# Context-gated residual, shared MLP and sixteen-expert routed layer over 2048 tokens

A Trainium2 kernel in raw Bass, and a series of changes to it. Each change is traced through the code, then its result is given.

The kernel runs three stages on 2048 tokens of width 512, with all five engines programmed by hand and ordered against one another only by semaphores. Stage 1 sorts tokens by context into 19 tiles, gathers them, normalizes, applies one of four context matrices before and after a gate, and scatters the rows to `xh`. Stage 2 transposes those rows, runs a shared gated MLP in four blocks of 512 tokens and produces router logits, from which the vector engine builds slot indices and weights. Stage 3 loops over sixteen experts: gpsimd gathers each expert's rows, the tensor engine multiplies, the scalar engine scales by `w_slot`, and gpsimd adds the result into `out` by accumulating DMA. The split operands are held as high and low parts, so those products are three matmuls into the same PSUM bank.

## The inputs

The reference program's inputs, by name, type and shape:

~~~text
x: float32 [4, 512, 512]
itok_BxS_13_99985: int32 [4, 512]
ctx_2048: float32 [4, 512, 512]
g_xattn: float32 [1]
g_ffn: float32 [1]
L0_ffn_input_ids: int32 [4, 256]
L0_ffn_gate_w: float32 [16, 512]
L0_ffn_gate_b: float32 [16]
L0_ffn_W1: float32 [16, 352, 512]
L0_ffn_W3: float32 [16, 352, 512]
L0_ffn_W2: float32 [16, 512, 352]
L0_ffn_Ws1: float32 [352, 512]
L0_ffn_Ws3: float32 [352, 512]
L0_ffn_Ws2: float32 [512, 352]
~~~

## The kernel

This version passes the check below. Parts that the changes do not touch are left out, as marked.

~~~python
import numpy as np
import concourse.bass as bass
from concourse import mybir
from contextlib import ExitStack
F32 = mybir.dt.float32
F32R = mybir.dt.float32r
BF16 = mybir.dt.bfloat16
I32 = mybir.dt.int32
ALU = mybir.AluOpType
ACT = mybir.ActivationFunctionType
AX = mybir.AxisListType
P = 128
TOK, D = 2048, 512
KD = D // P
NJ = TOK // P
E1, VOCAB1 = 4, 25000
NT = NJ + E1 - 1
E2, CAP = 16, 256
I_MLP = 352
NI = 3
IP = NI * P
LOG0 = I_MLP - 2 * P
TB = 4
NB = NJ // TB
BT = TB * P
NA = CAP // P
NQ = E2 * NA
EPS = 1e-5
PAD = TOK
C_ID, C_TRI, C_ONE, C_IOTA = 0, P, 2 * P, 3 * P
C_TOKP, C_TOKJ = 4 * P, 4 * P + NJ
C_KEEP = C_TOKJ + NJ
C_EM = C_KEEP + E2 * NJ
C_SPARE = C_EM + E2
C_END = C_SPARE + NQ
# ... lines 36 to 47 left out
def gated_layer(nc, x, ids, ctx_t, gates, w13, w2, gate_b, const, out):
    stack = ExitStack()
    with stack:
        def sb(name, shape, dt=F32):
            return stack.enter_context(nc.sbuf_tensor(name, shape, dt))
        def sem(name):
            return stack.enter_context(nc.semaphore(name))
        xh = nc.dram_tensor("xh", (TOK, 2 * D), F32).ap()
# ... lines 56 to 58 left out
        PC = KD * IP
        assert PC == NI * D
        SW = 3 * PC
        CX = E1 * KD * D
        slot0 = sb("slot0", [P, 2 * SW], F32R)
        arena = sb("arena", [P, 2 * CX + 4 * KD * P], F32R)
        SLOT = [(slot0[:, 0:SW], slot0[:, SW:2 * SW]),
# ... lines 66 to 70 left out
        A_LO = SW + 2 * PC
        A_HID = A_LO + KD * BT
        A_HI = A_HID + 4 * NI * BT
# ... lines 74 to 116 left out
        def bank(name):
            return stack.enter_context(nc.psum_tensor(name, [P, 512], F32))
# ... lines 119 to 152 left out
        g_idx, add_idx = sem("g_idx"), sem("add_idx")
        g_here = [sem(f"g_here{n}") for n in range(4)]
        g_ps, g_hi, g_lo = sem("g_ps"), sem("g_hi"), sem("g_lo")
        up3_ps, silu3, hid3, hid3_hi, hid3_lo = (sem(n) for n in ("up3_ps", "silu3", "hid3", "hid3_hi", "hid3_lo"))
        y3_ps, y3_ready = sem("y3_ps"), sem("y3_ready")
        added = [sem(f"added{n}") for n in range(2)]
        EARLY = NJ - 2
        block = stack.enter_context(nc.Block())
        def as_f32(ap):
            return ap.bitcast(F32)
        def landed(q, par):
            return 8 * q + 8 * (2 - par)
        def chunks(ap):
            return ap.rearrange("p (k t) -> p k t", k=KD)
        FIRST, LOOP0, LOOP1, LAST = -2, 5, 17, NT + 2
        def stage1(eng, step):
            for t in range(FIRST, LOOP0):
                step(t, t % 2, t)
            with eng.Fori(0, (LOOP1 - LOOP0) // 2) as i:
                step(eng.snap(i * 2 + LOOP0), LOOP0 % 2, None)
                step(eng.snap(i * 2 + (LOOP0 + 1)), (LOOP0 + 1) % 2, None)
            for t in range(LOOP1, LAST):
                step(t, t % 2, t)
        def have(known, k):
            return known is None or 0 <= known + k < NT
        def had(known, k):
            return known is None or (known > FIRST and 0 <= known - 1 + k < NT)
        def stage3(eng, step):
            for e in range(3):
                step(e, e % 2, e)
            with eng.Fori(0, E2 // 2 - 3) as i:
                step(eng.snap(i * 2 + 3), 1, None)
                step(eng.snap(i * 2 + 4), 0, None)
            for e in range(E2 - 3, E2):
                step(e, e % 2, e)
        def ctx_raw(e):
            if e < 2:
                return raw_flat[:, e * KD * D:(e + 1) * KD * D]
            return (ht if e == 2 else xh_sb)[:, :, :].rearrange("p a d -> p (a d)")
        def piece(ap, c):
            return ap[:, c * PC:(c + 1) * PC]
        @block.sync
        def _(sp):
            def load(s, c, known=True):
                if not (known and isinstance(s, int) and s == 0):
                    sp.wait_ge(w_lo[c], s)
                src = (w13[bass.ds(s, 1), :, c, :] if c < 2 else w2[bass.ds(s, 1), :, :])
                sp.dma_start(raw[:, c, :], src.rearrange("a p n -> (a p) n")).then_inc(raw_here[c], 16)
            sp.dma_start(tok_i[:, :], ids).then_inc(in_ids, 16)
            sp.dma_start(cst[:, :], const).then_inc(in_const, 16)
            sp.dma_start(gate_in[:, :], gates).then_inc(in_gates, 16)
            sp.dma_start(bias_b[:, :], gate_b).then_inc(in_bias, 16)
            for e in range(E1):
                sp.dma_start(ctx_raw(e), ctx_t[e, :, :]).then_inc(ctx_here[e], 16)
            sp.wait_ge(zeroed, 1)
            for a in range(NA):
                sp.dma_start(out[TOK + a * P:TOK + (a + 1) * P, :], zeros[:, :]).then_inc(spare_sent, 16)
            sp.wait_ge(ctx_lo_done, E1)
            for c in range(3):
                load(0, c)
            for n in range(2):
                last = NT - 1 - (NT - 1 - n) % 2
                sp.wait_ge(xh_sent[n], landed(last, n))
            def load_ht(j):
                if j >= 4:
                    sp.wait_ge(bT_ps, j - 3)
                sp.dma_start(ht[:, j % 4, :], xh_tiles[j, :, D:2 * D]).then_inc(ht_here[j % 4], 16)
            for j in range(4):
                load_ht(j)
            for c in range(3):
                load(1, c)
            for j in range(4, NJ):
                load_ht(j)
            for c in range(2):
                load(2, c)
            def store(j):
                sp.wait_ge(o_ready, j + 1)
                sp.dma_start(out_tiles[j, :, :], xh_sb[:, j % 2, 0:D]).then_inc(out_sent[j % 2], 16)
            for j in range(NJ):
                if j >= 2:
                    sp.wait_ge(o_ready, j - 1)
                sp.dma_start(xb[:, j % 2, :], xh_tiles[j, :, 0:D]).then_inc(x1_here[j % 2], 16)
                if j >= 1:
                    store(j - 1)
            store(NJ - 1)
            load(3, 0)
            with sp.Fori(2, E2 - 1) as s:
                load(sp.snap(s + 1), 1)
                load(s, 2)
                load(sp.snap(s + 2), 0)
            load(E2, 1)
            load(E2 - 1, 2)
            load(E2, 2)
            for a in range(NA):
                sp.wait_ge(added[a], 16 * E2)
        @block.gpsimd
        def _(pool):
            pool.memset(zeros[:, :], 0.0).then_inc(zeroed, 1)
            def index(n, table, q, col, done, count):
                pool.tensor_copy(cur[:, n:n + 1], table[:, bass.ds(q, 1), col]).then_inc(done, 1)
                pool.wait_ge(done, count)
                pool.nop(nofuse=True)
                return bass.IndirectOffsetOnAxis(ap=cur[:, n:n + 1], axis=0)
            pool.wait_ge(r1_idx, 1)
            for q in range(2):
                pool.indirect_dma_start(xa[:, q, :], None, x, index(q, idx1, q, 0, xa_idx, q + 1)).then_inc(xa_here[q], 16)
            def low_ctx(e):
                pool.wait_ge(ctx_hi_done, e + 1)
                pool.wait_ge(ctx_lo_done, e)
                c = slice(e * KD * D, (e + 1) * KD * D)
                pool.tensor_tensor(ctx_lo[:, c], ctx_raw(e), as_f32(ctx_hi[:, c]), ALU.subtract).then_inc(ctx_lo_done, 1)
            def step(t, par, known):
                if have(known, 0):
                    if had(known, -1):
                        pool.wait_ge(x1_ready, t - 1)
                    i = index(2 + par, idx1, t, 0, xb_idx, t + 1)
                    pool.indirect_dma_start(xb[:, par, :], None, x, i).then_inc(xb_here[par], 16)
                if have(known, 4):
                    pool.wait_ge(h_ready, t + 3)
                    i = index(par, idx1, t + 4, 0, xa_idx, t + 5)
                    pool.indirect_dma_start(xa[:, par, :], None, x, i).then_inc(xa_here[par], 16)
                if have(known, -2):
                    pool.wait_ge(xh_ready, t - 1)
                    i = index(4 + par, idx1, t - 2, 1, xh_idx, t - 1)
                    pool.indirect_dma_start(xh, i, xh_sb[:, par, :], None,
                                            bounds_check=TOK - 1, oob_is_err=False).then_inc(xh_sent[par], 16)
            low_ctx(E1 - 2)
            for t in range(FIRST, LOOP0):
                step(t, t % 2, t)
                if t == FIRST:
                    low_ctx(E1 - 1)
            with pool.Fori(0, (LOOP1 - LOOP0) // 2 - 1) as i:
                step(pool.snap(i * 2 + LOOP0), LOOP0 % 2, None)
                step(pool.snap(i * 2 + (LOOP0 + 1)), (LOOP0 + 1) % 2, None)
            for t in range(LOOP1 - 2, LAST):
                step(t, t % 2, t)
            def base(j):
                r = j % 2
                pool.wait_ge(x1_here[r], landed(j, r))
                pool.wait_ge(y2_copied, j + 1)
                if j >= 2:
                    pool.wait_ge(out_sent[r], landed(j - 2, r))
                pool.tensor_tensor(xh_sb[:, r, 0:D], ys[:, r, :], xb[:, r, :], ALU.add).then_inc(o_ready, 1)
            for j in range(EARLY):
                base(j)
            def gather(e, r, free):
                for a in range(NA):
                    n = 2 * r + a
                    if free:
                        pool.wait_ge(g_ps, (e - 2) * NA + a + 1)
                    i = index(n, idx2, e * NA + a, 0, g_idx, e * NA + a + 1)
                    pool.indirect_dma_start(ht[:, n, :], None, xh_rows, i).then_inc(g_here[n], 16)
            def add(e, first):
                for a in range(NA):
                    pool.wait_ge(y3_ready, e * NA + a + 1)
                    if not first and a == 0:
                        for b in range(NA):
                            pool.wait_ge(added[b], e * 16)
                    i = index(4 + a, idx2, e * NA + a, 1, add_idx, e * NA + a + 1)
                    pool.indirect_dma_start(out, i, ys[:, a, :], None,
                                            compute_op=ALU.add).then_inc(added[a], 16)
            pool.wait_ge(r2_idx, 1)
            gather(0, 0, False)
            for j in range(EARLY, NJ):
                base(j)
            gather(1, 1, False)
            pool.wait_ge(spare_sent, 16 * NA)
            for r in range(2):
                pool.wait_ge(out_sent[r], landed(NJ - 2 + r, r))
            gather(2, 0, True)
            gather(3, 1, True)
            gather(4, 0, True)
            add(0, True)
            with pool.Fori(0, E2 // 2 - 3) as i:
                gather(pool.snap(i * 2 + 5), 1, True)
                add(pool.snap(i * 2 + 1), False)
                gather(pool.snap(i * 2 + 6), 0, True)
                add(pool.snap(i * 2 + 2), False)
            gather(E2 - 1, 1, True)
            for e in range(E2 - 5, E2):
                add(e, False)
        @block.scalar
        def _(act):
            act.wait_ge(in_gates, 16)
            act.activation(tg[:, :], gate_in[:, :], ACT.Tanh).then_inc(tg_ready, 1)
            act.activation(s_sb[:, D:D + 2], gate_in[:, :], ACT.Silu)
            for e in range(E1):
                act.wait_ge(ctx_here[e], 16)
                act.activation(ctx_hi[:, e * KD * D:(e + 1) * KD * D], ctx_raw(e), ACT.Copy).then_inc(ctx_hi_done, 1)
            def norm(dst, src, col, done):
                act.activation(dst, src, ACT.Identity, scale=nwt[:, 3, col:col + 1],
                               bias=nwt[:, 4, col:col + 1]).then_inc(done, 1)
            def step(t, par, known):
                if have(known, -1):
                    act.wait_ge(gT_ps, t)
                    act.activation(gT[0], psT[1][:, :], ACT.Copy).then_inc(gT_hi, 1)
                if have(known, 0):
                    act.wait_ge(p_ps, t + 1)
                    if had(known, 0):
                        act.wait_ge(gu_ready, t)
                    act.activation(s_sb[:, 0:D], psG[0][:, :], ACT.Silu).then_inc(s_ready, 1)
                if have(known, 1):
                    act.wait_ge(hT_ps, t + 2)
                    act.activation(hT[0], psT[0][:, :], ACT.Copy).then_inc(hT_hi, 1)
                act.wait_ge(norm_ready, t + 3)
                if have(known, 2):
                    if had(known, 1):
                        act.wait_ge(hT_ps, t + 1)
                    norm(h[:, par, :], xa[:, par, :], 0, h_ready)
                if have(known, -2):
                    norm(xh_sb[:, par, D:2 * D], xh_sb[:, par, 0:D], 1, xh_ready)
            stage1(act, step)
            def split(s, c, r):
                act.wait_ge(raw_here[c], 16 * s + 16)
                act.activation(piece(SLOT[r][0], c), raw[:, c, :], ACT.Copy).then_inc(w_hi[c], 1)
            for c in range(3):
                split(0, c, 0)
            def transposed(j):
                act.wait_ge(bT_ps, j + 1)
                b = j // TB
                if b >= 2:
                    act.wait_ge(up_ps, seq_end(b - 2))
                act.activation(bl[b % 2][0][:, :, (j % TB) * P:(j % TB + 1) * P], chunks(psT[j % 2][:, :]),
                               ACT.Copy).then_inc(bT_hi, 1)
            def silu(n):
                b, c = SEQ[n]
                act.wait_ge(up_ps, n + 1)
                if n:
                    act.wait_ge(hid_ready, n)
                act.activation(s_sb[:, 0:BT], psG[2 * (n % 2)][:, :], ACT.Silu).then_inc(silu_ready, 1)
                if c == 2:
                    if b:
                        act.wait_ge(log_ps, b)
                    else:
                        act.wait_ge(spare_sent, 16 * NA)
                    act.activation(log_sb[:, :], psG[2 * (n % 2)][:, :], ACT.Copy).then_inc(log_copied, 1)
            def high(n):
                b, c = SEQ[n]
                act.wait_ge(hid_ready, n + 1)
                if b >= 2:
                    act.wait_ge(y2_ps, TB * (b - 1))
                act.activation(hid[:, b % 2, 0, c * BT:(c + 1) * BT], gu[:, 0:BT], ACT.Copy).then_inc(hid_hi, 1)
            def hidden(n):
                silu(n)
                high(n)
            def rows(j):
                act.wait_ge(y2_ps, j + 1)
                if j >= 2:
                    act.wait_ge(o_ready, j - 1)
                act.activation(ys[:, j % 2, :], psY[j % 2][:, :], ACT.Copy, scale=tg[:, 1:2]).then_inc(y2_copied, 1)
            def router(n, dst, src, f, **kw):
                act.wait_ge(soft_in, n)
                act.activation(dst[:, :, :], src[:, :, :], f, **kw).then_inc(soft, 1)
# ... lines 406 to 420 left out
                rows(j)
            hidden(2 * NI)
            hidden(2 * NI + 1)
            router(1, big[1], big[0], ACT.Exp, scale=-1.0)
            router(2, big[3], big[2], ACT.Ln)
            router(3, big[5], big[3], ACT.Sqrt)
            for n in range(2 * NI + 2, NB * NI - 1):
                hidden(n)
            silu(NB * NI - 1)
            for j in range(TB * (NB - 2), NJ):
                if j == TB * (NB - 2) + 2:
                    high(NB * NI - 1)
                rows(j)
            def gathered(e):
                for a in range(NA):
                    act.wait_ge(g_ps, e * NA + a + 1)
                    act.activation(bl[0][0][:, :, a * P:(a + 1) * P], chunks(psT[a][:, :]), ACT.Copy).then_inc(g_hi, 1)
            def rows3(e, first):
                if first:
                    act.wait_ge(r2_w, 1)
                for a in range(NA):
                    act.wait_ge(y3_ps, e * NA + a + 1)
                    if not first:
                        act.wait_ge(added[a], e * 16)
                    act.activation(ys[:, a, :], psY[a][:, :], ACT.Copy,
                                   scale=w_slot[:, bass.ds(e * NA + a, 1)]).then_inc(y3_ready, 1)
            def step(e, r, known):
                more = known is None or known + 1 < E2
                def silu(c):
                    act.wait_ge(up3_ps, e * NI + c + 1)
                    if known != 0 and c == 0:
                        act.wait_ge(hid3, e * NI)
                    act.activation(s_sb[:, c * CAP:(c + 1) * CAP], psG[c][:, 0:CAP], ACT.Silu).then_inc(silu3, 1)
                def high(c):
                    act.wait_ge(hid3, e * NI + c + 1)
                    if known != 0 and c == 0:
                        act.wait_ge(y3_ps, e * NA - NA)
                    act.activation(hid[:, r, 0, c * CAP:(c + 1) * CAP], gu[:, c * CAP:(c + 1) * CAP],
                                   ACT.Copy).then_inc(hid3_hi, 1)
                if more:
                    split(e + 2, 1, r)
                silu(0)
                if known != 0:
                    act.wait_ge(y3_ps, e * NA - NA)
                split(e + 1, 2, 1 - r)
                high(0)
                silu(1)
                high(1)
                silu(2)
                if more:
                    gathered(e + 1)
                high(2)
                if known is None or known + 3 <= E2:
                    split(e + 3, 0, 1 - r)
                if known is None or known > 0:
                    rows3(e - 1, known == 1)
            gathered(0)
            split(2, 0, 0)
            stage3(act, step)
            rows3(E2 - 1, False)
        @block.vector
        def _(dve):
            links = [0]
            def link(ins):
                links[0] += 1
                ins.then_inc(chain, 1)
                dve.wait_ge(chain, links[0])
            def S(n, w=1):
                return small[:, n * NJ:(n + w) * NJ]
            def SI(n, w=1):
                return small_i[:, n * NJ:(n + w) * NJ]
            def over(ap, n):
                return ap.unsqueeze(2).to_broadcast([P, ap.shape[1], n])
            def along(ap, n):
                return ap.unsqueeze(1).to_broadcast([P, n, ap.shape[1]])
            def low_ctx(e):
                dve.wait_ge(ctx_hi_done, e + 1)
                c = slice(e * KD * D, (e + 1) * KD * D)
                dve.tensor_tensor(ctx_lo[:, c], ctx_raw(e), as_f32(ctx_hi[:, c]), ALU.subtract).then_inc(ctx_lo_done, 1)
            dve.wait_ge(in_ids, 16)
            link(dve.tensor_copy(S(0), tok_i[:, :]))
# ... lines 502 to 508 left out
            run = S(8, E1).rearrange("p (e j) -> p e j", e=E1)
            dve.tensor_copy(S(12)[:, 0:E1], run[:, :, NJ - 1]).then_inc(r1_tot, 1)
            dve.wait_ge(r1_pre, 1)
            link(dve.tensor_scalar(cnt_i[:, 0, :], psY[0][:, E1:2 * E1], float(P - 1), None, ALU.add))
# ... lines 513 to 527 left out
            dve.tensor_tensor(q[:, :, 0:NT], q_w[0][:, :, 0:NT], over(tok_part[0], NT), ALU.mult)
            dve.tensor_tensor(q[:, :, NT:2 * NT], q_w[0][:, :, 0:NT], over(tok_part[1], NT), ALU.mult).then_inc(r1_hot, 1)
            link(dve.tensor_scalar(S(28, 2)[:, 0:NT], iota[:, 0:NT], float(P), S(14)[:, 0:1], ALU.mult, ALU.is_ge))
            for e in range(1, E1 - 1):
# ... lines 532 to 536 left out
            link(dve.tensor_copy(S(30, 2)[:, 0:NT], psY[1][:, 0:NT]))
            src = S(28, 2)[:, 0:NT]
            link(dve.scalar_tensor_tensor(src, psY[1][:, NT:2 * NT], float(PAD), S(30, 2)[:, 0:NT], ALU.add, ALU.add))
            dve.tensor_scalar(idx1[:, :, 0], src, float(TOK - 1), None, ALU.min)
            dve.tensor_copy(idx1[:, :, 1], src).then_inc(r1_idx, 1)
            low_ctx(1)
            dve.wait_ge(tg_ready, 1)
            NEWTON = 11
            def step(t, par, known):
                one, two = have(known, 2), have(known, -2)
                if two:
                    dve.wait_ge(y_ps, t - 1)
                    dve.wait_ge(xb_here[par], landed(t - 2, par))
                    if known == 2:
                        dve.wait_ge(ctx_lo_done, E1)
                    if known is None or known >= 4:
                        dve.wait_ge(xh_sent[par], landed(t - 4, par))
                    dve.scalar_tensor_tensor(xh_sb[:, par, 0:D], psY[0][:, :], tg[:, 0:1], xb[:, par, :],
                                             ALU.mult, ALU.add).then_inc(x1_ready, 1)
                def low_h():
                    dve.wait_ge(hT_hi, t + 2)
                    dve.tensor_tensor(hT[1], psT[0][:, :], as_f32(hT[0]), ALU.subtract).then_inc(hT_lo, 1)
                def gate():
                    dve.wait_ge(s_ready, t + 1)
                    if had(known, 0):
                        dve.wait_ge(gT_ps, t)
                    dve.tensor_tensor(gu[:, 0:D], s_sb[:, 0:D], psG[0][:, :], ALU.mult).then_inc(gu_ready, 1)
                if known == FIRST + 1:
                    low_h()
                if known == 0:
                    gate()
                    low_h()
                def low_g():
                    if have(known, -1):
                        dve.wait_ge(gT_hi, t)
                        dve.tensor_tensor(gT[1], psT[1][:, :], as_f32(gT[0]), ALU.subtract).then_inc(gT_lo, 1)
                cs = slice(0 if one else 1, 2 if two else 1)
                i = None
                if one:
# ... lines 576 to 586 left out
                if one or two:
# ... lines 588 to 596 left out
                    n = [0]
                    def nw(ins):
                        n[0] += 1
                        ins.then_inc(newton, 1)
                        dve.wait_ge(newton, base + n[0])
                    V, Y, T, R, B = (nwt[:, m, cs] for m in range(5))
                    nw(dve.tensor_scalar(V, mv[:, cs, 1], EPS, 0.5, ALU.add, ALU.mult))
                    nw(dve.tensor_scalar(Y.bitcast(I32), V.bitcast(I32), -0.5, float(0x5f3759df - (1 << 22) - (1 << 31)),
                                         ALU.mult, ALU.add))
                    for m in range(3):
                        nw(dve.tensor_tensor(T, V, Y, ALU.mult))
                        nw(dve.tensor_tensor(T, T, Y, ALU.mult))
                        if m == 2:
                            if had(known, 2):
                                dve.wait_ge(h_ready, t + 2)
                            if had(known, -2):
                                dve.wait_ge(xh_ready, t - 2)
                        nw(dve.scalar_tensor_tensor(R if m == 2 else Y, T, -1.5, Y, ALU.add, ALU.mult))
                    assert n[0] == NEWTON
                    dve.scalar_tensor_tensor(B, mv[:, cs, 0], -1.0, R, ALU.mult, ALU.mult).then_inc(norm_ready, 1)
                if have(known, 0) and known != 0:
                    gate()
                if have(known, 1) and known not in (FIRST + 1, 0):
                    low_h()
            def NORMS(k, known):
                return k + 1
            stage1(dve, step)
            def split(s, c, r):
                dve.wait_ge(w_hi[c], s + 1)
                dve.tensor_tensor(piece(SLOT[r][1], c), raw[:, c, :], as_f32(piece(SLOT[r][0], c)),
                                  ALU.subtract).then_inc(w_lo[c], 1)
            for c in range(3):
                split(0, c, 0)
            def transposed(j):
                dve.wait_ge(bT_hi, j + 1)
                b = bl[(j // TB) % 2]
                s = slice((j % TB) * P, (j % TB + 1) * P)
                dve.tensor_tensor(b[1][:, :, s], chunks(psT[j % 2][:, :]), as_f32(b[0][:, :, s]),
                                  ALU.subtract).then_inc(bT_lo, 1)
            def gate(n):
                dve.wait_ge(silu_ready, n + 1)
                if n:
                    dve.wait_ge(hid_hi, n)
                    dve.wait_ge(hid_lo, n)
                dve.tensor_tensor(gu[:, 0:BT], s_sb[:, 0:BT], psG[2 * (n % 2) + 1][:, :], ALU.mult).then_inc(hid_ready, 1)
            def low(n):
                b, c = SEQ[n]
                dve.wait_ge(hid_hi, n + 1)
                s = slice(c * BT, (c + 1) * BT)
                dve.tensor_tensor(hid[:, b % 2, 1, s], gu[:, 0:BT], as_f32(hid[:, b % 2, 0, s]),
                                  ALU.subtract).then_inc(hid_lo, 1)
            def hidden(n):
                gate(n)
                low(n)
            def take_logits(b):
                dve.wait_ge(log_ps, b + 1)
                src = psY[1][:, :].rearrange("p (j n) -> p j n", j=TB)[:, :, LOG0:LOG0 + E2]
                dve.tensor_copy(logits[:, b * TB:(b + 1) * TB, :], src).then_inc(log_ready, 1)
# ... lines 655 to 673 left out
            B = [x_[:, :, :] for x_ in big]
            L = logits[:, :, :]
            dve.wait_ge(log_ready, NB)
            dve.scalar_tensor_tensor(B[0], L, -1.0, L, ALU.mult, ALU.max).then_inc(soft_in, 1)
            dve.wait_ge(soft, 1)
# ... lines 679 to 705 left out
            by_e = B[3].rearrange("p j e -> p (j e)").rearrange("p (e j) -> p j e", e=E2)
            link(dve.tensor_tensor(by_e, pick[0], pick[1], ALU.add))
            flat = [b_.rearrange("p j e -> p (j e)") for b_ in B]
            link(dve.tensor_tensor_scan(flat[4], cst[:, C_KEEP:C_KEEP + E2 * NJ], flat[3], 0.0, ALU.mult, ALU.add))
            count = flat[4].rearrange("p (e j) -> p e j", e=E2)
            dve.tensor_copy(S(4), count[:, :, NJ - 1]).then_inc(r2_tot, 1)
            hidden(2 * NI + 4)
            hidden(NB * NI - 1)
            dve.wait_ge(r2_pre, 1)
            link(dve.tensor_tensor(flat[0].rearrange("p (e j) -> p e j", e=E2), count, over(psT[0][:, 0:E2], NJ), ALU.add))
            pos = flat[0].rearrange("p (e j) -> p j e", e=E2)
            for k in range(2):
                link(dve.tensor_tensor(B[6], pick[k], pos, ALU.mult))
                link(dve.tensor_reduce(S(8 + k), B[6], AX.X, ALU.add))
            link(dve.scalar_tensor_tensor(S(10, 2), S(2, 2), float(CAP), S(8, 2), ALU.mult, ALU.add))
            link(dve.tensor_scalar(SI(0, 2), S(10, 2), float(E2 * CAP - 1), None, ALU.add))
# ... lines 722 to 727 left out
            for k in range(2):
                dve.tensor_tensor(onehot[k], along(iota, NJ), over(S(12 + k), P), ALU.is_equal)
                q, tile = q_tok[k], q_w[k][:, :, 0:NQ]
                link(dve.tensor_tensor(tile, qn[0], qn[1][k], ALU.is_equal))
                for m in range(2):
                    i = dve.tensor_tensor(q[:, :, m * NQ:(m + 1) * NQ], tile, over(tok_part[m], NQ), ALU.mult)
                i.then_inc(r2_hot, 1)
            for k in range(2):
                link(dve.tensor_tensor(B[6], pick[k], B[5], ALU.mult))
                link(dve.tensor_reduce(S(5 + k), B[6], AX.X, ALU.add))
            link(dve.tensor_tensor(S(7), S(5), S(6), ALU.add))
            link(dve.reciprocal(S(7), S(7)))
            for k in range(2):
                link(dve.scalar_tensor_tensor(S(5 + k), S(5 + k), tg[:, 1:2], S(7), ALU.mult, ALU.mult))
            dve.wait_ge(r2_src, 1)
            U = [S(n, 2) for n in (16, 18, 20, 22)]
            link(dve.tensor_copy(U[3], psT[1][:, 0:NQ]))
            link(dve.tensor_tensor(U[3], psT[1][:, NQ:2 * NQ], U[3], ALU.add))
            link(dve.tensor_scalar(U[0], U[3], 0.0, None, ALU.is_equal))
            link(dve.tensor_scalar(U[1], U[3], 2.0, 2.0 * PAD + 1, ALU.mult, ALU.add))
            link(dve.scalar_tensor_tensor(idx2[:, :, 0], U[0], -2.0 * PAD, U[1], ALU.mult, ALU.add))
            link(dve.tensor_tensor(U[2], U[0], cst[:, C_SPARE:C_SPARE + NQ], ALU.mult))
            dve.scalar_tensor_tensor(idx2[:, :, 1], U[3], float(PAD), U[2], ALU.add, ALU.add).then_inc(r2_idx, 1)
            dve.wait_ge(r2_idx, 1)
            short = S(22, 2)[:, 0:NJ].bitcast(BF16)
            rest = S(5, 2)
            for m in range(3):
                link(dve.tensor_copy(short, rest))
                link(dve.tensor_copy(S(24 + 2 * m, 2), short))
                if m < 2:
                    link(dve.tensor_tensor(S(30, 2), rest, S(24 + 2 * m, 2), ALU.subtract))
                    rest = S(30, 2)
            def weigh(k):
                for m in (2, 1, 0):
                    w = over(S(24 + 2 * m, 2)[:, k * NJ:(k + 1) * NJ], NQ)
                    i = dve.tensor_tensor(q_w[k][:, :, m * NQ:(m + 1) * NQ], q_w[k][:, :, 0:NQ], w, ALU.mult)
                i.then_inc(r2_whot, 1)
            weigh(0)
            def gathered(e):
                for a in range(NA):
                    dve.wait_ge(g_hi, e * NA + a + 1)
                    s = slice(a * P, (a + 1) * P)
                    dve.tensor_tensor(bl[0][1][:, :, s], chunks(psT[a][:, :]), as_f32(bl[0][0][:, :, s]),
                                      ALU.subtract).then_inc(g_lo, 1)
            def step(e, r, known):
                more = known is None or known + 1 < E2
                def gate(c):
                    s = slice(c * CAP, (c + 1) * CAP)
                    dve.wait_ge(silu3, e * NI + c + 1)
                    if known != 0 and c == 0:
                        dve.wait_ge(hid3_lo, e * NI)
                    dve.tensor_tensor(gu[:, s], s_sb[:, s], psG[c][:, CAP:2 * CAP], ALU.mult).then_inc(hid3, 1)
                def low(c):
                    s = slice(c * CAP, (c + 1) * CAP)
                    dve.wait_ge(hid3_hi, e * NI + c + 1)
                    dve.tensor_tensor(hid[:, r, 1, s], gu[:, s], as_f32(hid[:, r, 0, s]), ALU.subtract).then_inc(hid3_lo, 1)
                if more:
                    split(e + 2, 1, r)
                gate(0)
                split(e + 1, 2, 1 - r)
                low(0)
                gate(1)
                low(1)
                gate(2)
                if more:
                    gathered(e + 1)
                low(2)
                if known is None or known + 3 <= E2:
                    split(e + 3, 0, 1 - r)
                if known == 0:
                    dve.wait_ge(r2_wsrc, 1)
                    link(dve.tensor_copy(U[0], psG[3][:, 0:NQ]))
                    link(dve.tensor_tensor(U[1], psG[3][:, NQ:2 * NQ], U[0], ALU.add))
                    dve.tensor_tensor(w_slot[:, :], psG[3][:, 2 * NQ:3 * NQ], U[1], ALU.add).then_inc(r2_w, 1)
            gathered(0)
            weigh(1)
            split(2, 0, 0)
            stage3(dve, step)
        @block.tensor
        def _(pe):
            def product(ps, left, right, n, total):
                for m, (a, b) in enumerate(((0, 0), (0, 1), (1, 0))):
                    ins = pe.matmul(ps, left[a], right[b], start=n == 0 and m == 0, stop=n == total - 1 and m == 2)
                return ins
            def transpose4(ps, src):
                for k in range(KD):
                    ins = pe.transpose(ps[:, k * P:(k + 1) * P], src[:, k * P:(k + 1) * P], ident)
                return ins
            pe.wait_ge(in_const, 16)
            pe.wait_ge(r1_tot, 1)
            pe.matmul(psY[0][:, 0:E1], tri, S12(small)[:, 0:E1], start=True, stop=True)
            pe.matmul(psY[0][:, E1:2 * E1], ones, S12(small)[:, 0:E1], start=True, stop=True).then_inc(r1_pre, 1)
            pe.wait_ge(r1_hot, 1)
            for j in range(NJ):
# ... lines 822 to 825 left out
            def weights(t):
                return pe.value_load(tile_e[0:1, bass.ds(t, 1)], min_val=0, max_val=E1 - 1)
            def ctx(w, k):
                return [c[:, bass.ds(w * (KD * D) + k * D, D)] for c in (ctx_hi, ctx_lo)]
            def step(t, par, known):
                if have(known, 0):
                    w = weights(t)
                    pe.wait_ge(ctx_lo_done, pe.snap(w + 1))
                if have(known, -1):
                    pe.wait_ge(gu_ready, t)
                    transpose4(psT[1], gu[:, 0:D]).then_inc(gT_ps, 1)
                if have(known, 0):
                    pe.wait_ge(hT_lo, t + 1)
                    for k in range(KD):
                        s = slice(k * P, (k + 1) * P)
                        ins = product(psG[0][:, :], [hT[0][:, s], hT[1][:, s]], ctx(w, k), k, KD)
                    ins.then_inc(p_ps, 1)
                if have(known, 1):
                    pe.wait_ge(h_ready, t + 2)
                    transpose4(psT[0], h[:, (par + 1) % 2, :]).then_inc(hT_ps, 1)
                if have(known, -1):
                    v = weights(t - 1)
                    pe.wait_ge(gT_lo, t)
                    if have(known, -2):
                        pe.wait_ge(x1_ready, t - 1)
                    for k in range(KD):
                        s = slice(k * P, (k + 1) * P)
                        ins = product(psY[0][:, :], [gT[0][:, s], gT[1][:, s]], ctx(v, k), k, KD)
                    ins.then_inc(y_ps, 1)
            stage1(pe, step)
            def transposed(j):
                pe.wait_ge(ht_here[j % 4], 16 * (j // 4 + 1))
                if j >= 2:
                    pe.wait_ge(bT_lo, j - 1)
                else:
                    pe.wait_ge(gT_lo, NT)
                transpose4(psT[j % 2], ht[:, j % 4, :]).then_inc(bT_ps, 1)
# ... lines 863 to 887 left out
            def down(j):
                b = j // TB
                if j % TB == 0:
                    pe.wait_ge(hid_lo, seq_end(b))
                    pe.wait_ge(w_lo[2], 1)
                if j % 2:
                    pe.wait_ge(log_ready, min(2 * (b // 2 + 1), NB))
                if j >= 2:
                    pe.wait_ge(y2_copied, j - 1)
                for c in range(NI):
                    o = c * BT + (j % TB) * P
                    left = [hid[:, b % 2, m, o:o + P] for m in range(2)]
                    right = [piece(s, 2)[:, c * D:(c + 1) * D] for s in SLOT[0]]
                    ins = product(psY[j % 2][:, :], left, right, c, NI)
                ins.then_inc(y2_ps, 1)
# ... lines 903 to 917 left out
            pe.wait_ge(r2_tot, 1)
            pe.matmul(psT[0][:, 0:E2], tri, small[:, 4 * NJ:5 * NJ], start=True, stop=True).then_inc(r2_pre, 1)
            def to_slots(k, ps, q, ready, n):
                pe.wait_ge(ready, k + 1)
                for j in range(NJ):
                    ins = pe.matmul(ps[:, 0:n], onehot[k][:, j, :], q[k][:, j, :],
                                    start=k == 0 and j == 0, stop=k == 1 and j == NJ - 1)
                return ins
            for j in range(TB * (NB - 2), NJ - 2):
                down(j)
            to_slots(0, psT[1], q_tok, r2_hot, 2 * NQ)
            down(NJ - 2)
            to_slots(1, psT[1], q_tok, r2_hot, 2 * NQ).then_inc(r2_src, 1)
            down(NJ - 1)
            def gathered(e, r, first):
                for a in range(NA):
                    n = 2 * r + a
                    pe.wait_ge(g_here[n], landed(e, r))
                    if not first:
                        pe.wait_ge(g_lo, (e - 1) * NA + a + 1)
                    transpose4(psT[a], ht[:, n, :]).then_inc(g_ps, 1)
            def down3(e, r, first):
                pe.wait_ge(hid3_lo, (e + 1) * NI)
                pe.wait_ge(w_lo[2], e + 2)
                for a in range(NA):
                    if not first:
                        pe.wait_ge(y3_ready, (e - 1) * NA + a + 1)
                    for c in range(NI):
                        o = c * CAP + a * P
                        left = [hid[:, 1 - r, m, o:o + P] for m in range(2)]
                        right = [piece(s, 2)[:, c * D:(c + 1) * D] for s in SLOT[r]]
                        ins = product(psY[a][:, :], left, right, c, NI)
                    ins.then_inc(y3_ps, 1)
            def step(e, r, known):
                pe.wait_ge(g_lo, (e + 1) * NA)
                for m in range(2):
                    pe.wait_ge(w_lo[m], e + 2)
                for c in range(NI):
                    if known != 0:
                        pe.wait_ge(hid3, (e - 1) * NI + c + 1)
                    for m in range(2):
                        for k in range(KD):
                            o = k * IP + c * P
                            left = [piece(s, m)[:, o:o + P] for s in SLOT[1 - r]]
                            ins = product(psG[c][:, m * CAP:(m + 1) * CAP], left,
                                          [part[:, k, 0:CAP] for part in bl[0]], k, KD)
                    ins.then_inc(up3_ps, 1)
                if known is None or known + 1 < E2:
                    gathered(e + 1, 1 - r, False)
                if known == 0:
                    to_slots(0, psG[3], q_w, r2_whot, 3 * NQ)
                    to_slots(1, psG[3], q_w, r2_whot, 3 * NQ).then_inc(r2_wsrc, 1)
                if known is None or known > 0:
                    down3(e - 1, r, known == 1)
            gathered(0, 0, True)
            stage3(pe, step)
            down3(E2 - 1, 1 - (E2 - 1) % 2, False)
SEQ = [(b, c) for b in range(NB - 2) for c in (2, 0, 1)] + [
    (NB - 2, 2), (NB - 1, 2), (NB - 2, 0), (NB - 2, 1), (NB - 1, 0), (NB - 1, 1)]
LOG_AT = [SEQ.index((b, 2)) + 1 for b in range(NB)]
def seq_end(b):
    return 1 + max(n for n, (a, _) in enumerate(SEQ) if a == b)
def S12(small):
    return small[:, 12 * NJ:13 * NJ]
def kernel(**inputs):
# ... lines 983 to 985 left out
    def side(w):
        e = w.shape[0]
        t = np.zeros((e, P, KD, IP), w.dtype)
        t[:, :, :, :I_MLP] = w.reshape(e, I_MLP, KD, P).transpose(0, 3, 2, 1)
        return t
    def down(w):
        e = w.shape[0]
        t = np.zeros((e, IP, D), w.dtype)
        t[:, :I_MLP, :] = w.transpose(0, 2, 1)
        return t.reshape(e, NI, P, D).transpose(0, 2, 1, 3).reshape(e, P, NI * D)
# ... lines 996 to 1010 left out
    args = [nc.dram_tensor(k, v.shape, mybir.dt.from_np(v.dtype), kind="ExternalInput").ap() for k, v in arrays.items()]
    args.append(nc.dram_tensor("out", (TOK + CAP, D), F32, kind="ExternalOutput").ap())
# ... lines 1013 to 1016 left out
~~~

## The check

Each version is built for the chip and then run in the instruction-level simulator with its race detector on. The run must end, and the outputs must be finite and agree with the reference within bounds. A version can fail by a data race (a PSUM bank conflict among them), a semaphore race, a deadlock, NaN or inf, wrong values, a read of memory that it has not written, or a refusal by the build. The simulator fills memory that was never written with NaN and refuses most reads of bytes that still belong to an earlier tile.

## Change 1, to the kernel above

~~~diff
--- before.py
+++ after.py
@@ -436,8 +436,6 @@
                     act.wait_ge(g_ps, e * NA + a + 1)
                     act.activation(bl[0][0][:, :, a * P:(a + 1) * P], chunks(psT[a][:, :]), ACT.Copy).then_inc(g_hi, 1)
             def rows3(e, first):
-                if first:
-                    act.wait_ge(r2_w, 1)
                 for a in range(NA):
                     act.wait_ge(y3_ps, e * NA + a + 1)
                     if not first:
@@ -476,6 +474,7 @@
                     rows3(e - 1, known == 1)
             gathered(0)
             split(2, 0, 0)
+            act.wait_ge(r2_w, 1)
             stage3(act, step)
             rows3(E2 - 1, False)
         @block.vector
@@ -710,6 +709,13 @@
             count = flat[4].rearrange("p (e j) -> p e j", e=E2)
             dve.tensor_copy(S(4), count[:, :, NJ - 1]).then_inc(r2_tot, 1)
             hidden(2 * NI + 4)
+            for k in range(2):
+                link(dve.tensor_tensor(B[6], pick[k], B[5], ALU.mult))
+                link(dve.tensor_reduce(S(5 + k), B[6], AX.X, ALU.add))
+            link(dve.tensor_tensor(S(7), S(5), S(6), ALU.add))
+            link(dve.reciprocal(S(7), S(7)))
+            for k in range(2):
+                link(dve.scalar_tensor_tensor(S(5 + k), S(5 + k), tg[:, 1:2], S(7), ALU.mult, ALU.mult))
             hidden(NB * NI - 1)
             dve.wait_ge(r2_pre, 1)
             link(dve.tensor_tensor(flat[0].rearrange("p (e j) -> p e j", e=E2), count, over(psT[0][:, 0:E2], NJ), ALU.add))
@@ -732,13 +738,14 @@
                 for m in range(2):
                     i = dve.tensor_tensor(q[:, :, m * NQ:(m + 1) * NQ], tile, over(tok_part[m], NQ), ALU.mult)
                 i.then_inc(r2_hot, 1)
-            for k in range(2):
-                link(dve.tensor_tensor(B[6], pick[k], B[5], ALU.mult))
-                link(dve.tensor_reduce(S(5 + k), B[6], AX.X, ALU.add))
-            link(dve.tensor_tensor(S(7), S(5), S(6), ALU.add))
-            link(dve.reciprocal(S(7), S(7)))
-            for k in range(2):
-                link(dve.scalar_tensor_tensor(S(5 + k), S(5 + k), tg[:, 1:2], S(7), ALU.mult, ALU.mult))
+            short = S(22, 2)[:, 0:NJ].bitcast(BF16)
+            rest = S(5, 2)
+            for m in range(3):
+                link(dve.tensor_copy(short, rest))
+                link(dve.tensor_copy(S(24 + 2 * m, 2), short))
+                if m < 2:
+                    link(dve.tensor_tensor(S(30, 2), rest, S(24 + 2 * m, 2), ALU.subtract))
+                    rest = S(30, 2)
             dve.wait_ge(r2_src, 1)
             U = [S(n, 2) for n in (16, 18, 20, 22)]
             link(dve.tensor_copy(U[3], psT[1][:, 0:NQ]))
@@ -748,21 +755,11 @@
             link(dve.scalar_tensor_tensor(idx2[:, :, 0], U[0], -2.0 * PAD, U[1], ALU.mult, ALU.add))
             link(dve.tensor_tensor(U[2], U[0], cst[:, C_SPARE:C_SPARE + NQ], ALU.mult))
             dve.scalar_tensor_tensor(idx2[:, :, 1], U[3], float(PAD), U[2], ALU.add, ALU.add).then_inc(r2_idx, 1)
-            dve.wait_ge(r2_idx, 1)
-            short = S(22, 2)[:, 0:NJ].bitcast(BF16)
-            rest = S(5, 2)
-            for m in range(3):
-                link(dve.tensor_copy(short, rest))
-                link(dve.tensor_copy(S(24 + 2 * m, 2), short))
-                if m < 2:
-                    link(dve.tensor_tensor(S(30, 2), rest, S(24 + 2 * m, 2), ALU.subtract))
-                    rest = S(30, 2)
-            def weigh(k):
+            for k in range(2):
                 for m in (2, 1, 0):
                     w = over(S(24 + 2 * m, 2)[:, k * NJ:(k + 1) * NJ], NQ)
                     i = dve.tensor_tensor(q_w[k][:, :, m * NQ:(m + 1) * NQ], q_w[k][:, :, 0:NQ], w, ALU.mult)
                 i.then_inc(r2_whot, 1)
-            weigh(0)
             def gathered(e):
                 for a in range(NA):
                     dve.wait_ge(g_hi, e * NA + a + 1)
@@ -794,14 +791,12 @@
                 low(2)
                 if known is None or known + 3 <= E2:
                     split(e + 3, 0, 1 - r)
-                if known == 0:
-                    dve.wait_ge(r2_wsrc, 1)
-                    link(dve.tensor_copy(U[0], psG[3][:, 0:NQ]))
-                    link(dve.tensor_tensor(U[1], psG[3][:, NQ:2 * NQ], U[0], ALU.add))
-                    dve.tensor_tensor(w_slot[:, :], psG[3][:, 2 * NQ:3 * NQ], U[1], ALU.add).then_inc(r2_w, 1)
             gathered(0)
-            weigh(1)
             split(2, 0, 0)
+            dve.wait_ge(r2_wsrc, 1)
+            link(dve.tensor_copy(U[0], psG[3][:, 0:NQ]))
+            link(dve.tensor_tensor(U[1], psG[3][:, NQ:2 * NQ], U[0], ALU.add))
+            dve.tensor_tensor(w_slot[:, :], psG[3][:, 2 * NQ:3 * NQ], U[1], ALU.add).then_inc(r2_w, 1)
             stage3(dve, step)
         @block.tensor
         def _(pe):
@@ -929,6 +924,8 @@
             down(NJ - 2)
             to_slots(1, psT[1], q_tok, r2_hot, 2 * NQ).then_inc(r2_src, 1)
             down(NJ - 1)
+            to_slots(0, psG[3], q_w, r2_whot, 3 * NQ)
+            to_slots(1, psG[3], q_w, r2_whot, 3 * NQ).then_inc(r2_wsrc, 1)
             def gathered(e, r, first):
                 for a in range(NA):
                     n = 2 * r + a
@@ -964,9 +961,6 @@
                     ins.then_inc(up3_ps, 1)
                 if known is None or known + 1 < E2:
                     gathered(e + 1, 1 - r, False)
-                if known == 0:
-                    to_slots(0, psG[3], q_w, r2_whot, 3 * NQ)
-                    to_slots(1, psG[3], q_w, r2_whot, 3 * NQ).then_inc(r2_wsrc, 1)
                 if known is None or known > 0:
                     down3(e - 1, r, known == 1)
             gathered(0, 0, True)
~~~

The change computes and splits the routing weights earlier on the vector engine, runs both `weigh` passes together, and produces `w_slot` through `psG[3]` before `stage3`, where the scalar engine now waits on `r2_w`. Two things are to be checked: whether `psG[3]` and `q_w[1]` are free of earlier use when rewritten, and whether `r2_whot`, `r2_wsrc` and `r2_w` can be reached without a cycle of waits.

In stage 2 the vector engine's `gate` reads `psG[2 * (n % 2) + 1]`, which is `psG[3]` for the last n, 11. `low(11)` follows and brings `hid_lo` to 12. `down(12)` waits for `seq_end(3)`, which is 12, and the tensor engine issues it ahead of both new `to_slots` calls; `stage3` fills only `psG[c]` with c below 3. `q_w[1][:, :, 0:NQ]` is read for `q_tok` on the vector engine before the second `r2_hot`. `r2_src` needs that count, and `weigh` follows `r2_src`. Its order `(2, 1, 0)` overwrites the source block last, and the tensor engine reads only after `r2_whot`. Both are free.

The vector engine's last wait on another engine before both `r2_whot` increments is `r2_src`. `down(NJ - 1)` needs `y2_copied` 14, from `rows(13)`, which needs `o_ready` 12 from the 14 early `base` calls. So `r2_wsrc` is reached. `gathered(0)` and `split(2, 0, 0)` on the vector engine need `g_hi` and `w_hi[0]`, which the scalar engine issues ahead of its wait on `r2_w`. No wait closes on itself.

Verdict: it passes the check.

Result: the version passed the check.

## Change 2, on top of change 1

~~~diff
--- before.py
+++ after.py
@@ -436,6 +436,8 @@
                     act.wait_ge(g_ps, e * NA + a + 1)
                     act.activation(bl[0][0][:, :, a * P:(a + 1) * P], chunks(psT[a][:, :]), ACT.Copy).then_inc(g_hi, 1)
             def rows3(e, first):
+                if first:
+                    act.wait_ge(r2_w, 1)
                 for a in range(NA):
                     act.wait_ge(y3_ps, e * NA + a + 1)
                     if not first:
@@ -474,7 +476,6 @@
                     rows3(e - 1, known == 1)
             gathered(0)
             split(2, 0, 0)
-            act.wait_ge(r2_w, 1)
             stage3(act, step)
             rows3(E2 - 1, False)
         @block.vector
~~~

The change moves the scalar engine's wait on `r2_w` from just before `stage3` into the first call of `rows3`. Two things are to be checked: whether every read of `w_slot` in `rows3` comes after the wait on `r2_w`, and whether the scalar engine's work in `step` ahead of that wait leaves untouched everything the vector engine still needs to form `w_slot`.

`step` calls `rows3(e - 1, known == 1)` unless `known` is 0, so the first call is `rows3(0, True)` in step 1. The moved wait stands there before the `for a` loop, whose `scale=w_slot[:, bass.ds(e * NA + a, 1)]` is the printed read of `w_slot`. The other fifteen calls stand behind it on the scalar engine's in-order queue, and `r2_w` stays at 1. Every read follows the wait.

To leave `gathered(0)` the scalar engine saw `g_ps` at 2. The tensor engine issues those transposes after both `to_slots` calls into `psG[3]`, and the Trainium skill's page "TensorE: Matmul & The Clock Gate" states that matmuls complete in program order, so `psG[3]` is full.

In step 0 the scalar engine runs `split(2, 1, 0)`, `silu(0)` and `split(1, 2, 1)`, which write weight slots and `s_sb` and read `raw` and `psG[0]`. `high(0)` then waits for `hid3` 1, which the vector engine's `gate(0)` gives, queued after the write of `w_slot`. `psG[3]`, `U[0]` and `U[1]` stay untouched.

Verdict: it passes the check.

Result: the version passed the check.

## Change 3, on top of change 1

~~~diff
--- before.py
+++ after.py
@@ -256,7 +256,7 @@
             pool.wait_ge(r1_idx, 1)
             for q in range(2):
                 pool.indirect_dma_start(xa[:, q, :], None, x, index(q, idx1, q, 0, xa_idx, q + 1)).then_inc(xa_here[q], 16)
-            def low_ctx(e):
+            for e in range(E1 - 2, E1):
                 pool.wait_ge(ctx_hi_done, e + 1)
                 pool.wait_ge(ctx_lo_done, e)
                 c = slice(e * KD * D, (e + 1) * KD * D)
@@ -276,11 +276,8 @@
                     i = index(4 + par, idx1, t - 2, 1, xh_idx, t - 1)
                     pool.indirect_dma_start(xh, i, xh_sb[:, par, :], None,
                                             bounds_check=TOK - 1, oob_is_err=False).then_inc(xh_sent[par], 16)
-            low_ctx(E1 - 2)
             for t in range(FIRST, LOOP0):
                 step(t, t % 2, t)
-                if t == FIRST:
-                    low_ctx(E1 - 1)
             with pool.Fori(0, (LOOP1 - LOOP0) // 2 - 1) as i:
                 step(pool.snap(i * 2 + LOOP0), LOOP0 % 2, None)
                 step(pool.snap(i * 2 + (LOOP0 + 1)), (LOOP0 + 1) % 2, None)
@@ -540,7 +537,7 @@
             dve.tensor_copy(idx1[:, :, 1], src).then_inc(r1_idx, 1)
             low_ctx(1)
             dve.wait_ge(tg_ready, 1)
-            NEWTON = 11
+            NEWTON = 8
             def step(t, par, known):
                 one, two = have(known, 2), have(known, -2)
                 if two:
@@ -564,7 +561,6 @@
                     low_h()
                 if known == 0:
                     gate()
-                    low_h()
                 def low_g():
                     if have(known, -1):
                         dve.wait_ge(gT_hi, t)
@@ -603,8 +599,10 @@
                     nw(dve.tensor_scalar(Y.bitcast(I32), V.bitcast(I32), -0.5, float(0x5f3759df - (1 << 22) - (1 << 31)),
                                          ALU.mult, ALU.add))
                     for m in range(3):
-                        nw(dve.tensor_tensor(T, V, Y, ALU.mult))
-                        nw(dve.tensor_tensor(T, T, Y, ALU.mult))
+                        for c in range(cs.start, cs.stop):
+                            i = dve.tensor_scalar(nwt[:, 2, c:c + 1], nwt[:, 1, c:c + 1], nwt[:, 1, c:c + 1],
+                                                  nwt[:, 0, c:c + 1], ALU.mult, ALU.mult)
+                        nw(i)
                         if m == 2:
                             if had(known, 2):
                                 dve.wait_ge(h_ready, t + 2)
@@ -615,7 +613,7 @@
                     dve.scalar_tensor_tensor(B, mv[:, cs, 0], -1.0, R, ALU.mult, ALU.mult).then_inc(norm_ready, 1)
                 if have(known, 0) and known != 0:
                     gate()
-                if have(known, 1) and known not in (FIRST + 1, 0):
+                if have(known, 1) and known != FIRST + 1:
                     low_h()
             def NORMS(k, known):
                 return k + 1
~~~

The change runs both gpsimd context subtractions before the first `step`, fuses two Newton multiplications into per-column `tensor_scalar` calls with `NEWTON` at 8, and moves `low_h` at step 0 to the end. Two things are to be checked: whether every column of `T` is complete when `scalar_tensor_tensor` reads it, and whether no engine needs `hT_lo` from step 0 before the vector engine can reach `low_h`.

For each column in `cs` one `tensor_scalar` forms `T` as Y times Y times V, and `nw(i)` puts the increment and the wait on the last one only. With two columns, column 0 is issued first on an in-order queue, and `scalar_tensor_tensor` is issued only after column 1 has completed. The Trainium skill's page "VectorE: DVE Perf Modes" states that a semaphore or one intervening op removes a stale read on the same engine: column 1 has the semaphore, column 0 both. The count is 2 + 3 × 2 = 8, equal to `NEWTON`. Every column is complete.

`low_h` at step 0 brings `hT_lo` to 2. The first wait for 2 is the tensor engine's `pe.wait_ge(hT_lo, t + 1)` in step 1, ahead of its next transpose into `psT[0]`. At step 0 the vector engine's `gate` needs `s_ready` 1, behind a product that needs `hT_lo` 1, not 2, and `ctx_lo_done`, whose last two counts gpsimd now gives before its first `step`. Newton needs `h_ready` 2 from the scalar engine's step -1. `hT_hi` 2 is issued before the scalar engine waits for `norm_ready` 3. No engine needs the second count sooner.

Verdict: it passes the check.

Result: the version passed the check.

## Change 4, on top of change 3

~~~diff
--- before.py
+++ after.py
@@ -156,7 +156,7 @@
         up3_ps, silu3, hid3, hid3_hi, hid3_lo = (sem(n) for n in ("up3_ps", "silu3", "hid3", "hid3_hi", "hid3_lo"))
         y3_ps, y3_ready = sem("y3_ps"), sem("y3_ready")
         added = [sem(f"added{n}") for n in range(2)]
-        EARLY = NJ - 2
+        EARLY = TB * (NB - 1)
         block = stack.enter_context(nc.Block())
         def as_f32(ap):
             return ap.bitcast(F32)
@@ -318,21 +318,18 @@
                 pool.wait_ge(out_sent[r], landed(NJ - 2 + r, r))
             gather(2, 0, True)
             gather(3, 1, True)
-            gather(4, 0, True)
             add(0, True)
-            with pool.Fori(0, E2 // 2 - 3) as i:
+            with pool.Fori(0, E2 // 2 - 2) as i:
+                add(pool.snap(i * 2 + 1), False)
+                gather(pool.snap(i * 2 + 4), 0, True)
+                add(pool.snap(i * 2 + 2), False)
                 gather(pool.snap(i * 2 + 5), 1, True)
-                add(pool.snap(i * 2 + 1), False)
-                gather(pool.snap(i * 2 + 6), 0, True)
-                add(pool.snap(i * 2 + 2), False)
-            gather(E2 - 1, 1, True)
-            for e in range(E2 - 5, E2):
+            for e in range(E2 - 3, E2):
                 add(e, False)
         @block.scalar
         def _(act):
             act.wait_ge(in_gates, 16)
             act.activation(tg[:, :], gate_in[:, :], ACT.Tanh).then_inc(tg_ready, 1)
-            act.activation(s_sb[:, D:D + 2], gate_in[:, :], ACT.Silu)
             for e in range(E1):
                 act.wait_ge(ctx_here[e], 16)
                 act.activation(ctx_hi[:, e * KD * D:(e + 1) * KD * D], ctx_raw(e), ACT.Copy).then_inc(ctx_hi_done, 1)
@@ -421,12 +418,9 @@
             router(1, big[1], big[0], ACT.Exp, scale=-1.0)
             router(2, big[3], big[2], ACT.Ln)
             router(3, big[5], big[3], ACT.Sqrt)
-            for n in range(2 * NI + 2, NB * NI - 1):
+            for n in range(2 * NI + 2, NB * NI):
                 hidden(n)
-            silu(NB * NI - 1)
             for j in range(TB * (NB - 2), NJ):
-                if j == TB * (NB - 2) + 2:
-                    high(NB * NI - 1)
                 rows(j)
             def gathered(e):
                 for a in range(NA):
@@ -536,6 +530,7 @@
             dve.tensor_scalar(idx1[:, :, 0], src, float(TOK - 1), None, ALU.min)
             dve.tensor_copy(idx1[:, :, 1], src).then_inc(r1_idx, 1)
             low_ctx(1)
+            low_ctx(2)
             dve.wait_ge(tg_ready, 1)
             NEWTON = 8
             def step(t, par, known):
@@ -552,15 +547,8 @@
                 def low_h():
                     dve.wait_ge(hT_hi, t + 2)
                     dve.tensor_tensor(hT[1], psT[0][:, :], as_f32(hT[0]), ALU.subtract).then_inc(hT_lo, 1)
-                def gate():
-                    dve.wait_ge(s_ready, t + 1)
-                    if had(known, 0):
-                        dve.wait_ge(gT_ps, t)
-                    dve.tensor_tensor(gu[:, 0:D], s_sb[:, 0:D], psG[0][:, :], ALU.mult).then_inc(gu_ready, 1)
                 if known == FIRST + 1:
                     low_h()
-                if known == 0:
-                    gate()
                 def low_g():
                     if have(known, -1):
                         dve.wait_ge(gT_hi, t)
@@ -611,8 +599,11 @@
                         nw(dve.scalar_tensor_tensor(R if m == 2 else Y, T, -1.5, Y, ALU.add, ALU.mult))
                     assert n[0] == NEWTON
                     dve.scalar_tensor_tensor(B, mv[:, cs, 0], -1.0, R, ALU.mult, ALU.mult).then_inc(norm_ready, 1)
-                if have(known, 0) and known != 0:
-                    gate()
+                if have(known, 0):
+                    dve.wait_ge(s_ready, t + 1)
+                    if had(known, 0):
+                        dve.wait_ge(gT_ps, t)
+                    dve.tensor_tensor(gu[:, 0:D], s_sb[:, 0:D], psG[0][:, :], ALU.mult).then_inc(gu_ready, 1)
                 if have(known, 1) and known != FIRST + 1:
                     low_h()
             def NORMS(k, known):
@@ -758,6 +749,10 @@
                     w = over(S(24 + 2 * m, 2)[:, k * NJ:(k + 1) * NJ], NQ)
                     i = dve.tensor_tensor(q_w[k][:, :, m * NQ:(m + 1) * NQ], q_w[k][:, :, 0:NQ], w, ALU.mult)
                 i.then_inc(r2_whot, 1)
+            dve.wait_ge(r2_wsrc, 1)
+            link(dve.tensor_copy(U[0], psG[3][:, 0:NQ]))
+            link(dve.tensor_tensor(U[1], psG[3][:, NQ:2 * NQ], U[0], ALU.add))
+            dve.tensor_tensor(w_slot[:, :], psG[3][:, 2 * NQ:3 * NQ], U[1], ALU.add).then_inc(r2_w, 1)
             def gathered(e):
                 for a in range(NA):
                     dve.wait_ge(g_hi, e * NA + a + 1)
@@ -791,10 +786,6 @@
                     split(e + 3, 0, 1 - r)
             gathered(0)
             split(2, 0, 0)
-            dve.wait_ge(r2_wsrc, 1)
-            link(dve.tensor_copy(U[0], psG[3][:, 0:NQ]))
-            link(dve.tensor_tensor(U[1], psG[3][:, NQ:2 * NQ], U[0], ALU.add))
-            dve.tensor_tensor(w_slot[:, :], psG[3][:, 2 * NQ:3 * NQ], U[1], ALU.add).then_inc(r2_w, 1)
             stage3(dve, step)
         @block.tensor
         def _(pe):
@@ -823,12 +814,12 @@
             def step(t, par, known):
                 if have(known, 0):
                     w = weights(t)
-                    pe.wait_ge(ctx_lo_done, pe.snap(w + 1))
                 if have(known, -1):
                     pe.wait_ge(gu_ready, t)
                     transpose4(psT[1], gu[:, 0:D]).then_inc(gT_ps, 1)
                 if have(known, 0):
                     pe.wait_ge(hT_lo, t + 1)
+                    pe.wait_ge(ctx_lo_done, pe.snap(w + 1))
                     for k in range(KD):
                         s = slice(k * P, (k + 1) * P)
                         ins = product(psG[0][:, :], [hT[0][:, s], hT[1][:, s]], ctx(w, k), k, KD)
~~~

The change lowers `EARLY`, reorders gathers and adds, adds `low_ctx(2)` on the vector engine, simplifies the gate and last `hidden`, and forms `w_slot` before `gathered(0)`. Two things are to be checked: whether `r2_wsrc` depends on nothing the vector engine issues after waiting for it, and whether each part of `ctx_lo` has one writer, so that `ctx_lo_done` counts finished contexts.

After both `r2_whot` increments the vector engine waits for `r2_wsrc`. The tensor engine still owes `down(15)` and two `to_slots` calls. `down(15)` needs `y2_copied` 14, from `rows(13)`, which needs `o_ready` 12, and `base(0)` to `base(11)` give that ahead of gpsimd's wait on `r2_idx`. Nothing later on the vector engine is needed, so this place holds.

For e = 2, `c = slice(e * KD * D, (e + 1) * KD * D)` is columns 4096 to 6143 of `ctx_lo`. The added `low_ctx(2)` writes them on the vector engine after its one wait, for `ctx_hi_done` 3. The gpsimd loop `for e in range(E1 - 2, E1)` still starts at 2 and writes the same columns after `ctx_hi_done` 3 and `ctx_lo_done` 2. Contexts 0 and 1 satisfy that 2; `low_ctx(2)` gives the third count, which gpsimd does not await before this write. The two writes are unordered.

The count is wrong too: five increments serve four contexts, so a wait for 4 can pass before context 3 is written. That needs gpsimd's first write to finish, so the unordered pair comes first.

Verdict: it fails with a data race.

Result: the version failed with a data race.

~~~text
RaceCondition: Single-core race (core 0)
WRITE(arena) without proper synchronization with prior op WRITE(arena) which is DVE instruction #39, but this WRITE is only synchronized with DVE instructions through #38.
Prior Instruction I-1587 : DVE TensorTensor wait:S[ctx_hi_done]>=3 out=[dt.float32r@arena_set+12288:[[18432, 128], [1, 2048]]] in=[dt.float32@ht_set:[[2048, 128], [1, 2048]], dt.float32@arena_set+4096:[[18432, 128], [1, 2048]]] op=AluOpType.subtract  update:S[ctx_lo_done]++1
Current Instruction I-228 :  PL TensorTensor wait:S[ctx_lo_done]>=2 out=[dt.float32r@arena_set+12288:[[18432, 128], [1, 2048]]] in=[dt.float32@ht_set:[[2048, 128], [1, 2048]], dt.float32@arena_set+4096:[[18432, 128], [1, 2048]]] op=AluOpType.subtract  update:S[ctx_lo_done]++1
~~~
